# GRU input projections: first-half products accumulated in spare PSUM columns of the gate banks, with the tensor engine's turn reordered

A Trainium2 kernel in raw Bass, reviewed for correctness before it was run.

## The reference

~~~python
import numpy as np
import jax
import jax.numpy as jnp
def _softmax(x, axis=-1):
    return jax.nn.softmax(x, axis=axis)
def _gelu(x):
    return jax.nn.gelu(x, approximate=True)
def _silu(x):
    return jax.nn.silu(x)
def _sigmoid(x):
    return jax.nn.sigmoid(x)
def _layernorm(x, axis=-1, eps=1e-05):
    m = jnp.mean(x, axis=axis, keepdims=True)
    v = jnp.var(x, axis=axis, keepdims=True)
    return (x - m) / jnp.sqrt(v + eps)
def _scatter_add(tgt, idx, src, axis=0):
    return tgt.at[idx].add(src)
def _segment_sum(src, seg, n):
    return jax.ops.segment_sum(src, seg, n)
kernel_name = 'mk_cond_resid_d1_seqx_r2_73e926'
def setup_inputs(seed: int=0):
    np.random.seed(seed)
    _w = jnp.asarray
    def _rec_inputs():
        import jax
        import jax.numpy as jnp
        _rk = jax.random.key(seed)
        x = 0.0001044 + 1 * jax.random.normal(jax.random.fold_in(_rk, 1), (16, 512, 512), jnp.float32)
        _lenS = 512 - jax.random.randint(jax.random.fold_in(_rk, 7), (16,), 0, max(1, 512 // 4) + 1, jnp.int32)
        _lenS2 = 512 - jax.random.randint(jax.random.fold_in(_rk, 8), (16,), 0, max(1, 512 // 4) + 1, jnp.int32)
        cond_1024 = 0.00141218 + 0.997886 * jax.random.normal(jax.random.fold_in(_rk, 11), (16, 512), jnp.float32)
        return (x, cond_1024)
    x, cond_1024 = _rec_inputs()
    def _L0_cond_setup():
        import jax, jax.numpy as jnp
        import numpy as np
        B, T, C = (64, 256, 512)
        key = jax.random.key(seed)
        ks = jax.random.split(key, 17)
        s_in = 1.0 / np.sqrt(C)
        def lin(kw, kb, fan_in):
            s = 1.0 / np.sqrt(fan_in)
            W = jax.random.uniform(kw, (C, fan_in), jnp.float32, -s, s)
            b = jax.random.uniform(kb, (C,), jnp.float32, -s, s)
            return (W, b)
        Wxz, bxz = lin(ks[0], ks[1], C)
        Whz, bhz = lin(ks[2], ks[3], C)
        Wxr, bxr = lin(ks[4], ks[5], C)
        Whr, bhr = lin(ks[6], ks[7], C)
        Wxh, bxh = lin(ks[8], ks[9], C)
        Whh, bhh = lin(ks[10], ks[11], C)
        Whq, bhq = lin(ks[12], ks[13], C)
        X = jax.random.normal(ks[14], (B, T, C), jnp.float32)
        h0 = jax.random.normal(ks[15], (B, C), jnp.float32)
        return {'X': X, 'h0': h0, 'Wxz': Wxz, 'bxz': bxz, 'Whz': Whz, 'bhz': bhz, 'Wxr': Wxr, 'bxr': bxr, 'Whr': Whr, 'bhr': bhr, 'Wxh': Wxh, 'bxh': bxh, 'Whh': Whh, 'bhh': bhh, 'Whq': Whq, 'bhq': bhq}
    _L0_cond_all = _L0_cond_setup()
    _L0_cond_in = {k: v for k, v in _L0_cond_all.items() if k in ('Wxz', 'bxz', 'Whz', 'bhz', 'Wxr', 'bxr', 'Whr', 'bhr', 'Wxh', 'bxh', 'Whh', 'bhh', 'Whq', 'bhq')}
    del _L0_cond_all
    return {'x': x, 'cond_1024': cond_1024, 'L0_cond_Wxz': _L0_cond_in['Wxz'], 'L0_cond_bxz': _L0_cond_in['bxz'], 'L0_cond_Whz': _L0_cond_in['Whz'], 'L0_cond_bhz': _L0_cond_in['bhz'], 'L0_cond_Wxr': _L0_cond_in['Wxr'], 'L0_cond_bxr': _L0_cond_in['bxr'], 'L0_cond_Whr': _L0_cond_in['Whr'], 'L0_cond_bhr': _L0_cond_in['bhr'], 'L0_cond_Wxh': _L0_cond_in['Wxh'], 'L0_cond_bxh': _L0_cond_in['bxh'], 'L0_cond_Whh': _L0_cond_in['Whh'], 'L0_cond_bhh': _L0_cond_in['bhh'], 'L0_cond_Whq': _L0_cond_in['Whq'], 'L0_cond_bhq': _L0_cond_in['bhq']}
def reference(x, cond_1024, L0_cond_Wxz, L0_cond_bxz, L0_cond_Whz, L0_cond_bhz, L0_cond_Wxr, L0_cond_bxr, L0_cond_Whr, L0_cond_bhr, L0_cond_Wxh, L0_cond_bxh, L0_cond_Whh, L0_cond_bhh, L0_cond_Whq, L0_cond_bhq):
    import jax
    import jax.numpy as jnp
    def _L0_cond_ref(X, h0, Wxz, bxz, Whz, bhz, Wxr, bxr, Whr, bhr, Wxh, bxh, Whh, bhh, Whq, bhq):
        import jax, jax.numpy as jnp
        import numpy as np
        B, T, C = (64, 256, 512)
        Xz = jnp.einsum('btc,hc->tbh', X, Wxz) + bxz
        Xr = jnp.einsum('btc,hc->tbh', X, Wxr) + bxr
        Xh = jnp.einsum('btc,hc->tbh', X, Wxh) + bxh
        def step(H, xs):
            xz, xr, xh = xs
            Z = jax.nn.sigmoid(xz + H @ Whz.T + bhz)
            R = jax.nn.sigmoid(xr + H @ Whr.T + bhr)
            H_tilda = jnp.tanh(xh + R * H @ Whh.T + bhh)
            H_new = Z * H + (1.0 - Z) * H_tilda
            Y = H_new @ Whq.T + bhq
            return (H_new, Y)
        _, Ys = jax.lax.scan(step, h0, (Xz, Xr, Xh))
        return jnp.transpose(Ys, (1, 0, 2))
    x = x + _L0_cond_ref(x, cond_1024, L0_cond_Wxz, L0_cond_bxz, L0_cond_Whz, L0_cond_bhz, L0_cond_Wxr, L0_cond_bxr, L0_cond_Whr, L0_cond_bhr, L0_cond_Wxh, L0_cond_bxh, L0_cond_Whh, L0_cond_bhh, L0_cond_Whq, L0_cond_bhq)
    return x
_drawn_inputs = setup_inputs
def setup_inputs(seed=0):
    import zlib
    import numpy as np
    out = dict(_drawn_inputs(seed))
    spreads = {}
    factors = {'cond_1024': 3.353,
     'L0_cond_bxz': 22.801,
     'L0_cond_Whz': 4.098,
     'L0_cond_bhz': 24.378,
     'L0_cond_Wxr': 8.0,
     'L0_cond_bxr': 200.0,
     'L0_cond_Whr': 8.0,
     'L0_cond_bhr': 200.0,
     'L0_cond_bxh': 4.701,
     'L0_cond_bhh': 4.614}
    for name, (base, spread) in spreads.items():
        noise = np.random.default_rng([zlib.crc32(name.encode()), seed]).standard_normal(out[name].shape)
        drawn = base * np.exp(spread * noise) if base else spread * noise
        out[name] = jnp.asarray(drawn.astype(out[name].dtype))
    for name, factor in factors.items():
        out[name] = (out[name] * factor).astype(out[name].dtype)
    return out
~~~

## The kernel before

This version passed the check below.

~~~python
from contextlib import ExitStack
import concourse.bass as bass
from concourse import mybir
F32 = mybir.dt.float32
ALU = mybir.AluOpType
ACT = mybir.ActivationFunctionType
P = 128
G = 4
Q = 32
B = 16
C = G * P
R, Z, H = range(3)
PARTS = [(0, 1), (1, 2), (2, 4)]
N = len(PARTS)
def gru(nc, x_t, x_res, h0, w_x, w_h, w_q, b_gate, b_out, out):
    turns = x_t.shape[0]
    pairs = 2 * turns
    half = G // 2
    W = P + P // 2
    CW = G * W
    YW = P // 2
    with ExitStack() as ctx:
        def sb(name, shape):
            return ctx.enter_context(nc.sbuf_tensor(name, shape, F32))
        def bank(name, banks=1):
            return ctx.enter_context(nc.psum_tensor(name, [P, 512 * banks], F32))
        def sem(name):
            return ctx.enter_context(nc.semaphore(name))
        wx = [sb(f"wx_{n}", [P, G, CW]) for n in "vu"]
        wh = [sb(f"wh{g}", [P, G, C]) for g in range(3)]
        wq = sb("wq", [P, G, C])
        w_sum = [sb(f"t{n}", [P, half, CW]) for n in range(1, 5)]
        bias_in = sb("bias_in", [2, G, 2 * W])
        ones = sb("ones", [2, Q])
        bias_rows = sb("bias_rows", [P, 2, W])
        bias_out = sb("bias_out", [P, P])
        xr = sb("xr", [P, 2, G, Q])
        x_first = sb("x_first", [P, 2, G, Q])
        x_b1 = sb("x_b1", [P, half, Q])
        x_sum = {n: sb(f"s{n}", [P, half, Q]) for n in range(1, 5)}
        p16 = sb("p16", [P, W])
        p167 = sb("p167", [P, W])
        wq_sum = [sb(f"yt{n}", [P, half, G * YW]) for n in range(1, 5)]
        h_sum = {n: sb(f"ys{n}", [P, half, Q]) for n in range(1, 5)}
        q16 = sb("q16", [P, YW])
        q167 = sb("q167", [P, YW])
        bias_q = sb("bias_q", [P, 3 * YW])
        y_io = sb("y_io", [P, 2, P])
        scanned = sb("scanned", [P, 2, G, 3 * B, 2])
        states = scanned[:, :, :, :, 1]
        h0_in = sb("h0_in", [P, G, B])
        zeros = sb("zeros", [P, 512])
        scan_by = sb("scan_by", [P, G, B, 2])
        scan_on = sb("scan_on", [P, G, B, 2])
        z_not, cand, kept = scan_by[:, :, :, 1], scan_on[:, :, :, 0], scan_on[:, :, :, 1]
        reset_state = sb("reset_state", [P, G, 2 * B])
        pre_t = [sb(f"pre_t{g}", [P, G, Q]) for g in range(3)]
        r_gate = sb("r_gate", [P, G, B])
        z_gate = sb("z_gate", [P, G, B])
        gates = [bank(f"gates{a}", 2) for a in range(2)]
        y_bank = bank("y_bank")
        p16_bank = bank("p16_bank")
        p5_bank = bank("p5_bank")
        p7_bank = bank("p7_bank")
        zeros_ready = sem("zeros_ready")
        zeroed = sem("zeroed")
        wx_loaded = [sem("wv_loaded"), sem("wu_loaded")]
        wh_loaded = [sem(f"wh_loaded{g}") for g in range(3)]
        wq_loaded = sem("wq_loaded")
        bias_out_loaded = sem("bias_out_loaded")
        t_ready = [sem(f"t{n}_ready") for n in range(1, 5)]
        bias_loaded = sem("bias_loaded")
        biases_in = sem("biases_in")
        bias_ready = sem("bias_ready")
        h0_loaded = sem("h0_loaded")
        h0_ready = sem("h0_ready")
        ones_ready = sem("ones_ready")
        x_first_loaded = sem("x_first_loaded")
        p5_filled = sem("p5_filled")
        q_filled = sem("q_filled")
        y_filled = sem("y_filled")
        xr_loaded = sem("xr_loaded")
        xr_used = sem("xr_used")
        s1_ready = sem("s1_ready")
        s2_ready = sem("s2_ready")
        s4_ready = sem("s4_ready")
        s3_ready = sem("s3_ready")
        xb_loaded = sem("xb_loaded")
        xb_used = sem("xb_used")
        p1_done = sem("p1_done")
        p56_done = sem("p56_done")
        p7_done = sem("p7_done")
        p16_copied = sem("p16_copied")
        p167_ready = sem("p167_ready")
        va_put = sem("va_put")
        ua_put = sem("ua_put")
        vb_put = sem("vb_put")
        ub_put = sem("ub_put")
        yt_ready = [sem(f"yt{n}_ready") for n in range(1, 5)]
        bias_q_ready = sem("bias_q_ready")
        ys13_ready = sem("ys13_ready")
        ys2_ready = sem("ys2_ready")
        ys4_ready = sem("ys4_ready")
        q1_done = sem("q1_done")
        q2_done = sem("q2_done")
        q6_done = sem("q6_done")
        q57_done = sem("q57_done")
        q34_done = sem("q34_done")
        q16_copied = sem("q16_copied")
        q167_ready = sem("q167_ready")
        yv_a_put = sem("yv_a_put")
        y_u_put = sem("y_u_put")
        yv_b_put = sem("yv_b_put")
        y_loaded = [sem("y_loaded0"), sem("y_loaded1")]
        y_projected = sem("y_projected")
        y_added = sem("y_added")
        stored = [sem("stored0"), sem("stored1")]
        pre_done = [sem("r_pre_done"), sem("z_pre_done"), sem("h_pre_done")]
        r_turned = [sem(f"r_turned{h}") for h in range(N)]
        z_turned = sem("z_turned")
        h_turned = [sem(f"h_turned{h}") for h in range(N)]
        r_ready = [sem(f"r_ready{h}") for h in range(N)]
        z_ready = sem("z_ready")
        cand_ready = [sem(f"cand_ready{h}") for h in range(N)]
        reset_ready = [sem(f"reset_ready{h}") for h in range(N)]
        state_ready = [sem(f"state_ready{h}") for h in range(N)]
        block = ctx.enter_context(nc.Block())
        Z_AT = 512 - P
        R_AT = (512, 512 + W)
        H_AT = 512 + P // 2
        Q16_AT, Q5_AT, Q7_AT, Y_AT = 0, YW, 2 * YW, (3 * YW, 3 * YW + P)
        def flat(t):
            return t.rearrange("p m b -> p (m b)")
        def v_cols(par):
            return gates[par][:, Z_AT:Z_AT + W]
        def u_cols(par):
            return gates[par][:, H_AT:H_AT + W]
        def gate_rows(g, par, rows):
            if g == R:
                return gates[par][rows, 512:512 + 2 * W].rearrange("p (a c) -> p a c", a=2)[:, :, 0:P // 2]
            at = Z_AT if g == Z else H_AT
            return gates[par][rows, at:at + P]
        def gate_part(g, par, a, b):
            at = R_AT[a // half] - (a // half) * (P // 2) if g == R else Z_AT if g == Z else H_AT
            return gates[par][:, at + Q * a:at + Q * b]
        def state_before(c):
            par, s = divmod(c, 2)
            return states[:, 1 - par, :, 2 * B:3 * B] if s == 0 else states[:, par, :, B:2 * B]
        def turn_loop(eng, turn):
            turn(0, first=True, last=False)
            with eng.Fori(1, turns - 1) as i:
                turn(i, first=False, last=False)
            turn(turns - 1, first=False, last=True)
        @block.sync
        def _(sp):
            def load_xr(n):
                sp.dma_start(xr[:], x_t[n]).then_inc(xr_loaded, 16)
            def load_xb(n):
                sp.dma_start(x_b1[:], x_t[n][:, 1, half:G]).then_inc(xb_loaded, 16)
            def load_res(k, par):
                sp.dma_start(y_io[:, par], x_res[k]).then_inc(y_loaded[par], 16)
            def store(k, par):
                sp.wait_ge(y_added, k + 1)
                sp.dma_start(out[k], y_io[:, par]).then_inc(stored[par], 16)
            def turn(i, reload, last):
                if not last:
                    sp.wait_ge(xr_used, i)
                    sp.wait_ge(s3_ready, i)
                    load_xr(i + 1)
                if reload:
                    for par in range(2):
                        sp.wait_ge(stored[par], 16 * (i - 1))
                        load_res(2 * i - 2 + par, par)
                if not last:
                    sp.wait_ge(xb_used, i)
                    load_xb(i + 1)
                for par in range(2):
                    store(2 * i - 2 + par, par)
            sp.dma_start(x_first[:], x_t[0]).then_inc(x_first_loaded, 16)
            sp.dma_start(wx[0][:], w_x[0]).then_inc(wx_loaded[0], 16)
            sp.dma_start(h0_in[:], h0).then_inc(h0_loaded, 16)
            sp.dma_start(wx[1][:], w_x[1]).then_inc(wx_loaded[1], 16)
            for g in range(3):
                sp.dma_start(wh[g][:], w_h[g]).then_inc(wh_loaded[g], 16)
            load_xr(1)
            load_xb(1)
            sp.wait_ge(wh_loaded[H], 16)
            sp.dma_start(bias_out[:], b_out).then_inc(bias_out_loaded, 16)
            sp.dma_start(wq[:], w_q).then_inc(wq_loaded, 16)
            load_res(0, 0)
            load_res(1, 1)
            turn(1, reload=False, last=False)
            with sp.Fori(2, turns - 1) as i:
                turn(i, reload=True, last=False)
            turn(turns - 1, reload=True, last=True)
            for par in range(2):
                sp.wait_ge(stored[par], 16 * (turns - 1))
                load_res(pairs - 2 + par, par)
            for par in range(2):
                store(pairs - 2 + par, par)
            for par in range(2):
                sp.wait_ge(stored[par], 16 * turns)
        @block.gpsimd
        def _(pool):
            def sum_1(n):
                pool.wait_ge(xr_loaded, 16 * n)
                nc.gpsimd.tensor_tensor(x_sum[1][:], xr[:, 1, 0:half], xr[:, 1, half:G], ALU.add).then_inc(s1_ready, 1)
            def sum_2(n):
                pool.wait_ge(s1_ready, n)
                nc.gpsimd.tensor_tensor(x_sum[2][:], x_sum[1][:], xr[:, 0, 0:half], ALU.subtract).then_inc(s2_ready, 1)
            def sum_4(n):
                pool.wait_ge(s2_ready, n)
                nc.gpsimd.tensor_tensor(x_sum[4][:], xr[:, 0, half:G], x_sum[2][:], ALU.subtract).then_inc(s4_ready, 1)
            def sum_3():
                nc.gpsimd.tensor_tensor(x_sum[3][:], xr[:, 0, 0:half], xr[:, 1, 0:half], ALU.subtract
                                        ).then_inc(s3_ready, 1)
            def output_biases():
                pool.wait_ge(bias_out_loaded, 16)
                nc.gpsimd.tensor_copy(bias_q[:, 0:YW], bias_out[:, 0:YW])
                nc.gpsimd.tensor_tensor(bias_q[:, YW:2 * YW], bias_out[:, YW:P], bias_out[:, 0:YW], ALU.subtract)
                nc.gpsimd.memset(bias_q[:, 2 * YW:3 * YW], 0.0).then_inc(bias_q_ready, 1)
            def turn(i, first, last):
                if first:
                    output_biases()
                if not last:
                    pool.wait_ge(state_ready[N - 1], 4 * i + 2)
                    sum_1(i + 1)
                    pool.wait_ge(z_turned, 4 * i + 2)
                    sum_2(i + 1)
                    pool.wait_ge(z_turned, 4 * i + 3)
                    sum_3()
                    pool.wait_ge(z_turned, 4 * i + 4)
                    sum_4(i + 1)
            nc.gpsimd.memset(zeros[:], 0.0).then_inc(zeros_ready, 1)
            nc.gpsimd.memset(ones[:], 1.0).then_inc(ones_ready, 1)
            nc.gpsimd.memset(scanned[:], 0.0).then_inc(zeroed, 1)
            nc.gpsimd.memset(scan_by[:], 0.0).then_inc(zeroed, 1)
            nc.gpsimd.memset(reset_state[:], 0.0).then_inc(zeroed, 1)
            pool.wait_ge(zeroed, 3)
            pool.wait_ge(h0_loaded, 16)
            nc.gpsimd.tensor_copy(states[:, 1, :, 2 * B:3 * B], h0_in[:]).then_inc(h0_ready, 1)
            turn_loop(pool, turn)
        @block.tensor
        def _(pe):
            ALL, WIDE, NARROW = (0, W), (0, P), (P, W)
            def products(to, at, of, w, m, cols, start=False, stop=False):
                a, b = cols
                for j in range(G):
                    mm = nc.tensor.matmul(to[Q * j:Q * (j + 1), at + a:at + b], of[:, m, :], w[:, m, W * j + a:W * j + b],
                                          start=start, stop=stop, skip_group_check=True)
                return mm
            def y_product(at, of, w):
                for m in range(half):
                    for j in range(G):
                        mm = nc.tensor.matmul(y_bank[Q * j:Q * (j + 1), at:at + YW], of(m), w(m, j), start=False,
                                              stop=(m == half - 1), skip_group_check=True)
                return mm
            def state(par, part):
                return lambda m: states[:, par, part * half + m, B:3 * B]
            def state_sum(n):
                return lambda m: h_sum[n][:, m, :]
            def wq_part(part, col):
                return lambda m, j: wq[:, part * half + m, P * j + col:P * j + col + YW]
            def wq_of(n):
                return lambda m, j: wq_sum[n - 1][:, m, YW * j:YW * (j + 1)]
            def q1():
                y_product(Q16_AT, state(0, 0), wq_part(0, 0)).then_inc(q1_done, 1)
            def q2():
                y_product(Y_AT[0], state(0, 1), wq_part(1, 0)).then_inc(q2_done, 1)
            def q3():
                y_product(Y_AT[0] + YW, state_sum(4), wq_part(1, YW)).then_inc(q34_done, 1)
            def q4():
                y_product(Y_AT[1], state(1, 1), wq_of(4))
            def q5():
                y_product(Q5_AT, state_sum(1), wq_of(1)).then_inc(q57_done, 1)
            def q6():
                y_product(Q16_AT, state_sum(2), wq_of(2)).then_inc(q6_done, 1)
            def q7():
                y_product(Q7_AT, state_sum(3), wq_of(3))
            def project_y(par):
                to, at = ((p7_bank, 0), (y_bank, Y_AT[1]))[par]
                for m in range(G):
                    for h, (a, _) in enumerate(PARTS):
                        if m == a:
                            pe.wait_ge(state_ready[h], 2 * pairs - 1 + 2 * par)
                    for j in range(G):
                        mm = nc.tensor.matmul(to[Q * j:Q * (j + 1), at:at + P],
                                              states[:, par, m, B:3 * B], wq[:, m, P * j:P * (j + 1)], start=False,
                                              stop=(m == G - 1), skip_group_check=True)
                return mm
            def recur(g, i, c, first=False):
                t = 4 * i + c
                par, s = divmod(c, 2)
                if first and c == 0:
                    pe.wait_ge(wh_loaded[g], 16)
                for m in range(G):
                    for h, (a, _) in enumerate(PARTS):
                        if m == a and g == R:
                            pe.wait_ge(state_ready[h], t + 1)
                        if m == a and g == H:
                            pe.wait_ge(reset_ready[h], t + 1)
                    if g == H:
                        of = reset_state[:, m, B:2 * B] if s == 0 else reset_state[:, m, :]
                    else:
                        of = state_before(c)[:, m] if s == 0 else states[:, par, m, 0:2 * B]
                    rows = B if s == 0 else 2 * B
                    for j in range(G):
                        w = wh[g][:, m, P * j:P * (j + 1)]
                        if g == R:
                            w = w.rearrange("p (a c) -> p a c", a=2)
                        mm = nc.tensor.matmul(gate_rows(g, par, slice(Q * j, Q * j + rows)), of, w, start=False,
                                              stop=(m == G - 1), skip_group_check=True)
                mm.then_inc(pre_done[g], 1)
            def p1(m, cols):
                return products(p16_bank, 0, xr[:, 0, 0:half], wx[0][:, 0:half], m, cols,
                                start=(m == 0 and cols[0] == 0), stop=(m == half - 1))
            def p6(m, cols):
                return products(p16_bank, 0, x_sum[2], w_sum[1], m, cols, stop=(m == half - 1))
            def p5(m, cols):
                return products(p5_bank, 0, x_sum[1], w_sum[0], m, cols, stop=(m == half - 1))
            def p7(m, cols):
                return products(p7_bank, 0, x_sum[3], w_sum[2], m, cols, start=(m == 0 and cols[0] == 0),
                                stop=(m == half - 1))
            def p2(m, cols):
                return products(gates[0], Z_AT, xr[:, 0, half:G], wx[0][:, half:G], m, cols)
            def p3(m):
                return products(gates[0], H_AT, x_sum[4], wx[1][:, half:G], m, ALL)
            def p4(m, cols):
                return products(gates[1], Z_AT, x_b1, w_sum[3], m, cols)
            def keep_busy(count):
                for n in range(count):
                    j = n % G
                    nc.tensor.matmul(p7_bank[Q * j:Q * (j + 1), :], zeros[:, 0:Q], zeros[:], start=True, stop=True)
            def first_products(par, n):
                pe.wait_ge(wx_loaded[n], 16)
                for m in range(G):
                    if n == 1:
                        products(gates[par], H_AT, x_first[:, par], wx[1], m, ALL)
                    else:
                        for cols in (WIDE, NARROW):
                            products(gates[par], Z_AT, x_first[:, par], wx[0], m, cols)
            def turn(i, first, last):
                recur(R, i, 0, first)
                if first:
                    first_products(1, 1)
                recur(Z, i, 0, first)
                if not first:
                    pe.wait_ge(yt_ready[1], 1)
                    pe.wait_ge(ys2_ready, i)
                    q6()
                recur(H, i, 0, first)
                if not first:
                    pe.wait_ge(t_ready[2], 1)
                    pe.wait_ge(s3_ready, i)
                    p7(0, ALL)
                    p7(1, ALL).then_inc(p7_done, 1)
                    pe.wait_ge(yt_ready[2], 1)
                    pe.wait_ge(q16_copied, i)
                    q7()
                if not last:
                    pe.wait_ge(xr_loaded, 16 * (i + 1))
                    p1(0, ALL)
                recur(R, i, 1)
                recur(Z, i, 1)
                if not first:
                    q5()
                recur(H, i, 1)
                if not last:
                    p1(1, ALL).then_inc(p1_done, 1)
                if not first:
                    pe.wait_ge(xb_loaded, 16 * i)
                    pe.wait_ge(t_ready[3], 2)
                    pe.wait_ge(vb_put, i)
                    for m in range(half):
                        for cols in (WIDE, NARROW):
                            mm = p4(m, cols)
                    mm.then_inc(xb_used, 1)
                if not last:
                    if first:
                        pe.wait_ge(t_ready[0], 1)
                    pe.wait_ge(s1_ready, i + 1)
                    pe.wait_ge(p5_filled, i + 1)
                    p5(0, ALL)
                recur(R, i, 2)
                recur(Z, i, 2)
                if not first:
                    pe.wait_ge(yt_ready[3], 1)
                    if last:
                        pe.wait_ge(yv_b_put, i)
                    else:
                        pe.wait_ge(q_filled, i + 1)
                    q4()
                recur(H, i, 2)
                if not last:
                    if first:
                        pe.wait_ge(t_ready[1], 1)
                    pe.wait_ge(s2_ready, i + 1)
                    pe.wait_ge(va_put, i + 1)
                    p6(0, ALL)
                    p6(1, ALL)
                    p5(1, ALL).then_inc(p56_done, 1)
                if not first:
                    pe.wait_ge(ys4_ready, i)
                    q3()
                if not last:
                    if first:
                        pe.wait_ge(wq_loaded, 16)
                        pe.wait_ge(q_filled, 1)
                    q1()
                recur(R, i, 3)
                recur(Z, i, 3)
                if not last:
                    p2(0, WIDE)
                recur(H, i, 3)
                if last:
                    pe.wait_ge(y_filled, 2)
                    project_y(0).then_inc(y_projected, 1)
                else:
                    pe.wait_ge(ua_put, i + 1)
                    p2(0, NARROW)
                    for cols in (WIDE, NARROW):
                        p2(1, cols)
                    pe.wait_ge(s4_ready, i + 1)
                    for m in range(half):
                        mm = p3(m)
                    mm.then_inc(xr_used, 1)
                    pe.wait_ge(yv_a_put, i + 1)
                    q2()
            pe.wait_ge(zeros_ready, 1)
            for to in (y_bank, p5_bank):
                for j in range(G):
                    nc.tensor.matmul(to[Q * j:Q * (j + 1), :], zeros[:, 0:Q], zeros[:], start=True, stop=True)
            pe.wait_ge(ones_ready, 1)
            pe.wait_ge(bias_loaded, 16)
            for par in range(2):
                for at, cols in ((Z_AT, P), (512, 2 * P)):
                    for j in range(G):
                        mm = nc.tensor.matmul(gates[par][Q * j:Q * (j + 1), at:at + cols], ones[:],
                                              bias_in[:, j, at - Z_AT:at - Z_AT + cols], start=True, stop=True)
            mm.then_inc(biases_in, 1)
            keep_busy(4)
            pe.wait_ge(x_first_loaded, 16)
            first_products(0, 0)
            keep_busy(9)
            first_products(0, 1)
            pe.wait_ge(bias_ready, 1)
            first_products(1, 0)
            turn_loop(pe, turn)
            project_y(1).then_inc(y_projected, 1)
        @block.scalar
        def _(act):
            def fill_p5():
                nc.scalar.copy(p5_bank[:, 0:W], bias_rows[:, 1]).then_inc(p5_filled, 1)
            def fill_q():
                nc.scalar.copy(y_bank[:, 0:3 * YW], bias_q[:]).then_inc(q_filled, 1)
            def copy_q1(i):
                act.wait_ge(q1_done, i + 1)
                nc.scalar.copy(y_bank[:, Y_AT[0]:Y_AT[0] + YW], y_bank[:, Q16_AT:Q16_AT + YW]).then_inc(yv_a_put, 1)
            def copy_p16(n):
                act.wait_ge(p56_done, n)
                nc.scalar.copy(p16[:], p16_bank[:, 0:W]).then_inc(p16_copied, 1)
            def turn(i, first, last):
                for c in range(4):
                    t = 4 * i + c
                    mine = slice(B * (c % 2), B * (c % 2 + 1))
                    if c == 2:
                        if first:
                            act.wait_ge(bias_q_ready, 1)
                        else:
                            act.wait_ge(y_u_put, i)
                            nc.scalar.copy(y_bank[:, Y_AT[1]:Y_AT[1] + YW], q167[:]).then_inc(yv_b_put, 1)
                        if not last:
                            fill_q()
                    elif c == 3:
                        if not last:
                            copy_p16(i + 1)
                        if not first:
                            act.wait_ge(y_added, 2 * i)
                        if not last:
                            copy_q1(i)
                        else:
                            nc.scalar.copy(p7_bank[:, 0:P], bias_out[:]).then_inc(y_filled, 1)
                            nc.scalar.copy(y_bank[:, Y_AT[1]:Y_AT[1] + P], bias_out[:]).then_inc(y_filled, 1)
                    for h, (a, b) in enumerate(PARTS):
                        act.wait_ge(r_turned[h], t + 1)
                        nc.scalar.activation(r_gate[:, a:b], pre_t[R][:, a:b, mine], ACT.Sigmoid
                                             ).then_inc(r_ready[h], 1)
                    act.wait_ge(z_turned, t + 1)
                    nc.scalar.activation(z_not, pre_t[Z][:, :, mine], ACT.Sigmoid, scale=-1.0)
                    nc.scalar.activation(z_gate[:], pre_t[Z][:, :, mine], ACT.Sigmoid).then_inc(z_ready, 1)
                    if c == 0 and not first:
                        act.wait_ge(q6_done, i)
                        nc.scalar.copy(q16[:], y_bank[:, Q16_AT:Q16_AT + YW]).then_inc(q16_copied, 1)
                    elif c == 1 and not last:
                        if not first:
                            act.wait_ge(ub_put, i)
                        fill_p5()
                    for h, (a, b) in enumerate(PARTS):
                        act.wait_ge(h_turned[h], t + 1)
                        nc.scalar.activation(cand[:, a:b], pre_t[H][:, a:b, mine], ACT.Tanh
                                             ).then_inc(cand_ready[h], 1)
            act.dma_start(bias_in[:], b_gate).then_inc(bias_loaded, 16)
            act.wait_ge(biases_in, 1)
            nc.scalar.copy(bias_rows[:].rearrange("p a c -> p (a c)"), gates[1][:, Z_AT:Z_AT + 2 * W]
                           ).then_inc(bias_ready, 1)
            turn_loop(act, turn)
        @block.vector
        def _(dve):
            def turn_pre(g, par, part, done):
                a, b = part
                nc.vector.transpose(flat(pre_t[g][:, a:b]), gate_part(g, par, a, b)).then_inc(done, 1)
            def add_y(par, loads, y):
                dve.wait_ge(y_loaded[par], 16 * loads)
                nc.vector.tensor_tensor(y_io[:, par, :], y, y_io[:, par, :], ALU.add).then_inc(y_added, 1)
            def outputs(par):
                return y_bank[:, Y_AT[par]:Y_AT[par] + P]
            def state_sums(i):
                h_a0, h_a1, h_b0, h_b1 = (states[:, par, part * half:(part + 1) * half, B:3 * B]
                                          for par in range(2) for part in range(2))
                for h in range(N):
                    dve.wait_ge(state_ready[h], 4 * i + 1)
                nc.vector.tensor_tensor(h_sum[1][:], h_b0, h_b1, ALU.add)
                nc.vector.tensor_tensor(h_sum[3][:], h_a0, h_b0, ALU.subtract).then_inc(ys13_ready, 1)
                dve.wait_ge(ys13_ready, i)
                nc.vector.tensor_tensor(h_sum[2][:], h_sum[1][:], h_a0, ALU.subtract).then_inc(ys2_ready, 1)
                dve.wait_ge(ys2_ready, i)
                nc.vector.tensor_tensor(h_sum[4][:], h_a1, h_sum[2][:], ALU.subtract).then_inc(ys4_ready, 1)
            def put_y(i):
                q5, q7 = (y_bank[:, at:at + YW] for at in (Q5_AT, Q7_AT))
                dve.wait_ge(q16_copied, i)
                dve.wait_ge(q57_done, i)
                nc.vector.tensor_tensor(q167[:], q16[:], q7, ALU.add).then_inc(q167_ready, 1)
                nc.vector.tensor_tensor(y_bank[:, Y_AT[0] + YW:Y_AT[0] + P], q16[:], q5, ALU.add)
                dve.wait_ge(q167_ready, i)
                nc.vector.tensor_tensor(y_bank[:, Y_AT[1] + YW:Y_AT[1] + P], q167[:], q5, ALU.add).then_inc(y_u_put, 1)
            def put_va(n):
                dve.wait_ge(p1_done, n)
                nc.vector.tensor_tensor(v_cols(0), p16_bank[:, 0:W], bias_rows[:, 0], ALU.add).then_inc(va_put, 1)
            def put_ua(n):
                dve.wait_ge(p16_copied, n)
                nc.vector.tensor_tensor(u_cols(0), p16[:], p5_bank[:, 0:W], ALU.add).then_inc(ua_put, 1)
            def put_ub(n):
                dve.wait_ge(p7_done, n)
                nc.vector.tensor_tensor(p167[:], p16[:], p7_bank[:, 0:W], ALU.add).then_inc(p167_ready, 1)
                dve.wait_ge(p167_ready, n)
                nc.vector.tensor_tensor(u_cols(1), p167[:], p5_bank[:, 0:W], ALU.add).then_inc(ub_put, 1)
            def output_weight_sums(first, last):
                low, high = (wq[:].rearrange("p m (j c) -> p m j c", j=G)[:, :, :, c:c + YW] for c in (0, YW))
                t = [w[:].rearrange("p m (j c) -> p m j c", j=G) for w in wq_sum]
                operands = (high[:, 0:half], low[:, 0:half]), (high[:, half:G], t[0]), (high[:, half:G], high[:, 0:half]), \
                    (low[:, half:G], t[1])
                for n in range(first - 1, last):
                    if n % 2 == 1:
                        dve.wait_ge(yt_ready[n // 2], 1)
                    nc.vector.tensor_tensor(t[n], *operands[n], ALU.subtract).then_inc(yt_ready[n], 1)
            def put_vb():
                nc.vector.tensor_tensor(v_cols(1), p167[:], bias_rows[:, 0], ALU.add).then_inc(vb_put, 1)
            def renew(t, h, par, s):
                a, b = PARTS[h]
                dve.wait_ge(cand_ready[h], t + 1)
                for m in range(a, b):
                    mm = nc.vector.tensor_tensor_scan(
                        scanned[:, par, m, (1 + s) * B:(2 + s) * B, :].rearrange("p b k -> p (b k)"),
                        scan_by[:, m].rearrange("p b k -> p (b k)"), scan_on[:, m].rearrange("p b k -> p (b k)"),
                        0.0, ALU.mult, ALU.add)
                mm.then_inc(state_ready[h], 1)
            def add_t4(m):
                nc.vector.tensor_tensor(w_sum[3][:, m], wx[0][:, half + m], w_sum[1][:, m], ALU.subtract
                                        ).then_inc(t_ready[3], 1)
            def turn(i, first, last):
                for c in range(4):
                    t = 4 * i + c
                    par, s = divmod(c, 2)
                    old = state_before(c)
                    if c == 0 and not first:
                        state_sums(i)
                    elif c == 1 and not first:
                        put_ub(i)
                    elif c == 2 and first:
                        dve.wait_ge(wq_loaded, 16)
                        output_weight_sums(1, 2)
                    elif c == 2:
                        put_y(i)
                    elif c == 3:
                        if not first:
                            dve.wait_ge(q34_done, i)
                            if not last:
                                dve.wait_ge(q1_done, i + 1)
                            add_y(0, i, outputs(0))
                        if not last:
                            put_ua(i + 1)
                        if not first:
                            add_y(1, i, outputs(1))
                        if first:
                            output_weight_sums(3, 3)
                    dve.wait_ge(pre_done[R], t + 1)
                    for h in range(N):
                        turn_pre(R, par, PARTS[h], r_turned[h])
                    for h, (a, b) in enumerate(PARTS):
                        dve.wait_ge(r_ready[h], t + 1)
                        nc.vector.tensor_tensor(reset_state[:, a:b, B:2 * B], r_gate[:, a:b], old[:, a:b], ALU.mult
                                                ).then_inc(reset_ready[h], 1)
                    if first and c == 0:
                        nc.vector.tensor_tensor(w_sum[2][:], wx[1][:, half:G], wx[1][:, 0:half], ALU.subtract
                                                ).then_inc(t_ready[2], 1)
                        dve.wait_ge(t_ready[1], 1)
                        add_t4(0)
                    dve.wait_ge(pre_done[Z], t + 1)
                    turn_pre(Z, par, (0, G), z_turned)
                    if c == 1 and not first:
                        put_vb()
                    elif c == 3 and first:
                        output_weight_sums(4, 4)
                    elif c == 2 and not last:
                        put_va(i + 1)
                    dve.wait_ge(z_ready, t + 1)
                    nc.vector.tensor_tensor(kept, z_gate[:], old, ALU.mult)
                    if first and c == 1:
                        add_t4(1)
                    dve.wait_ge(pre_done[H], t + 1)
                    for h in range(N):
                        turn_pre(H, par, PARTS[h], h_turned[h])
                    for h in range(N):
                        renew(t, h, par, s)
            dve.wait_ge(bias_ready, 1)
            dve.wait_ge(wx_loaded[0], 16)
            dve.wait_ge(wx_loaded[1], 16)
            nc.vector.tensor_tensor(w_sum[0][:], wx[1][:, 0:half], wx[0][:, 0:half], ALU.subtract
                                    ).then_inc(t_ready[0], 1)
            dve.wait_ge(t_ready[0], 1)
            nc.vector.tensor_tensor(w_sum[1][:], wx[1][:, half:G], w_sum[0][:], ALU.subtract).then_inc(t_ready[1], 1)
            dve.wait_ge(h0_ready, 1)
            for h in range(N):
                dve.sem_inc(state_ready[h], 1)
            turn_loop(dve, turn)
            dve.wait_ge(y_projected, 1)
            add_y(0, turns, p7_bank[:, 0:P])
            dve.wait_ge(y_projected, 2)
            add_y(1, turns, outputs(1))
_W = "L0_cond_"
def kernel(**inputs):
    import numpy as _np
    import concourse.bacc as _bacc
    from concourse import mybir as _mybir
    from concourse.bass_utils import run_bass_kernel_spmd as _run
    x = _np.asarray(inputs["x"])
    batch, steps, chans = x.shape
    pairs = steps // 2
    def by_block(v):
        return v.reshape(*v.shape[:-1], G, Q, G).swapaxes(-1, -2).reshape(v.shape)
    def weight(name, blocked):
        w = _np.asarray(inputs[_W + name]).T.reshape(P, G, C)
        return by_block(w) if blocked else w
    def bias(name):
        return _np.asarray(inputs[_W + name])
    def in_vu(r, z, h):
        r, z, h = (v.reshape(*v.shape[:-1], G, P) for v in (r, z, h))
        return _np.concatenate([z, r[..., :P // 2], h, r[..., P // 2:]], axis=-1)
    def in_rows(v):
        return _np.repeat(v.reshape(G, -1), Q, axis=0)
    data = {
        "x_t": x.reshape(batch, pairs // 2, 2, 2, P, G).transpose(1, 4, 2, 5, 3, 0).reshape(pairs // 2, P, 2, G, Q),
        "x_res": x.reshape(batch, pairs, 2, G, P).transpose(1, 3, 2, 0, 4).reshape(pairs, P, P),
        "h0": _np.asarray(inputs["cond_1024"]).T.reshape(P, G, batch),
        "b_gate": _np.stack([in_vu(*(by_block(bias(a + g)) for g in "rzh")) for a in ("bx", "bh")]),
        "b_out": in_rows(bias("bhq")),
        "w_q": weight("Whq", False),
    }
    vu = in_vu(*(weight("Wx" + g, True) for g in "rzh"))
    for n, part in zip("vu", _np.split(vu, 2, axis=-1)):
        data["w_x" + n] = part.reshape(P, G, -1)
    for g in "rzh":
        data["w_h" + g] = weight("Wh" + g, True)
    nc = _bacc.Bacc("TRN2", target_bir_lowering=False, num_devices=1)
    arrays, a = {}, {}
    for name, v in data.items():
        v = _np.ascontiguousarray(v)
        arrays[f"in_{name}"] = v
        a[name] = nc.dram_tensor(f"in_{name}", v.shape, _mybir.dt.from_np(v.dtype), kind="ExternalInput").ap()
    out = nc.dram_tensor("out", (pairs, P, P), _mybir.dt.float32, kind="ExternalOutput").ap()
    gru(nc, a["x_t"], a["x_res"], a["h0"], [a["w_x" + n] for n in "vu"], [a["w_h" + g] for g in "rzh"], a["w_q"],
        a["b_gate"], a["b_out"], out)
    r = _run(nc, [arrays], core_ids=[0])
    y = _np.asarray(r.results[0]["out"]).reshape(pairs, G, 2, batch, P)
    return _np.ascontiguousarray(y.transpose(3, 0, 2, 1, 4)).reshape(batch, steps, chans)
~~~

## The change

The products p2 and p4 no longer accumulate directly into the live gate columns. They go into a free 192-column region (`X_AT`) of the same two-bank gate tensors. ScalarE seeds that region with the p1 result or the bias, and VectorE later adds it into `v_cols`. Each product then fits one bank and needs no WIDE/NARROW split, and p1, p2 and p4 can be issued earlier in the turn, and p7 at the end of the turn before, to fill gaps in the recurrence. The bias matmul is widened so that the new columns start with their written-bits set.

~~~diff
--- before.py
+++ after.py
@@ -29,9 +29,9 @@
         wx = [sb(f"wx_{n}", [P, G, CW]) for n in "vu"]
         wh = [sb(f"wh{g}", [P, G, C]) for g in range(3)]
         wq = sb("wq", [P, G, C])
         w_sum = [sb(f"t{n}", [P, half, CW]) for n in range(1, 5)]
-        bias_in = sb("bias_in", [2, G, 2 * W])
+        bias_in = sb("bias_in", [2, G, 3 * W])
         ones = sb("ones", [2, Q])
         bias_rows = sb("bias_rows", [P, 2, W])
         bias_out = sb("bias_out", [P, P])
         xr = sb("xr", [P, 2, G, Q])
@@ -79,16 +79,18 @@
         p5_filled = sem("p5_filled")
         q_filled = sem("q_filled")
         y_filled = sem("y_filled")
         xr_loaded = sem("xr_loaded")
-        xr_used = sem("xr_used")
         s1_ready = sem("s1_ready")
         s2_ready = sem("s2_ready")
         s4_ready = sem("s4_ready")
         s3_ready = sem("s3_ready")
         xb_loaded = sem("xb_loaded")
-        xb_used = sem("xb_used")
+        xa_filled = sem("xa_filled")
+        xb_filled = sem("xb_filled")
         p1_done = sem("p1_done")
+        p2_done = sem("p2_done")
+        p4_done = sem("p4_done")
         p56_done = sem("p56_done")
         p7_done = sem("p7_done")
         p16_copied = sem("p16_copied")
         p167_ready = sem("p167_ready")
@@ -125,15 +127,18 @@
         reset_ready = [sem(f"reset_ready{h}") for h in range(N)]
         state_ready = [sem(f"state_ready{h}") for h in range(N)]
         block = ctx.enter_context(nc.Block())
         Z_AT = 512 - P
+        X_AT = Z_AT - W
         R_AT = (512, 512 + W)
         H_AT = 512 + P // 2
         Q16_AT, Q5_AT, Q7_AT, Y_AT = 0, YW, 2 * YW, (3 * YW, 3 * YW + P)
         def flat(t):
             return t.rearrange("p m b -> p (m b)")
         def v_cols(par):
             return gates[par][:, Z_AT:Z_AT + W]
+        def x_cols(par):
+            return gates[par][:, X_AT:X_AT + W]
         def u_cols(par):
             return gates[par][:, H_AT:H_AT + W]
         def gate_rows(g, par, rows):
             if g == R:
@@ -163,17 +168,17 @@
                 sp.wait_ge(y_added, k + 1)
                 sp.dma_start(out[k], y_io[:, par]).then_inc(stored[par], 16)
             def turn(i, reload, last):
                 if not last:
-                    sp.wait_ge(xr_used, i)
-                    sp.wait_ge(s3_ready, i)
+                    sp.wait_ge(p2_done, i)
+                    sp.wait_ge(s4_ready, i)
                     load_xr(i + 1)
                 if reload:
                     for par in range(2):
                         sp.wait_ge(stored[par], 16 * (i - 1))
                         load_res(2 * i - 2 + par, par)
                 if not last:
-                    sp.wait_ge(xb_used, i)
+                    sp.wait_ge(p4_done, i)
                     load_xb(i + 1)
                 for par in range(2):
                     store(2 * i - 2 + par, par)
             sp.dma_start(x_first[:], x_t[0]).then_inc(x_first_loaded, 16)
@@ -242,9 +247,9 @@
             turn_loop(pool, turn)
         @block.tensor
         def _(pe):
             ALL, WIDE, NARROW = (0, W), (0, P), (P, W)
-            def products(to, at, of, w, m, cols, start=False, stop=False):
+            def products(to, at, of, w, m, cols=ALL, start=False, stop=False):
                 a, b = cols
                 for j in range(G):
                     mm = nc.tensor.matmul(to[Q * j:Q * (j + 1), at + a:at + b], of[:, m, :], w[:, m, W * j + a:W * j + b],
                                           start=start, stop=stop, skip_group_check=True)
@@ -310,33 +315,32 @@
                             w = w.rearrange("p (a c) -> p a c", a=2)
                         mm = nc.tensor.matmul(gate_rows(g, par, slice(Q * j, Q * j + rows)), of, w, start=False,
                                               stop=(m == G - 1), skip_group_check=True)
                 mm.then_inc(pre_done[g], 1)
-            def p1(m, cols):
-                return products(p16_bank, 0, xr[:, 0, 0:half], wx[0][:, 0:half], m, cols,
-                                start=(m == 0 and cols[0] == 0), stop=(m == half - 1))
-            def p6(m, cols):
-                return products(p16_bank, 0, x_sum[2], w_sum[1], m, cols, stop=(m == half - 1))
-            def p5(m, cols):
-                return products(p5_bank, 0, x_sum[1], w_sum[0], m, cols, stop=(m == half - 1))
-            def p7(m, cols):
-                return products(p7_bank, 0, x_sum[3], w_sum[2], m, cols, start=(m == 0 and cols[0] == 0),
+            def p1(m):
+                return products(p16_bank, 0, xr[:, 0, 0:half], wx[0][:, 0:half], m, start=(m == 0),
                                 stop=(m == half - 1))
-            def p2(m, cols):
-                return products(gates[0], Z_AT, xr[:, 0, half:G], wx[0][:, half:G], m, cols)
+            def p6(m):
+                return products(p16_bank, 0, x_sum[2], w_sum[1], m, stop=(m == half - 1))
+            def p5(m):
+                return products(p5_bank, 0, x_sum[1], w_sum[0], m, stop=(m == half - 1))
+            def p7(m):
+                return products(p7_bank, 0, x_sum[3], w_sum[2], m, start=(m == 0), stop=(m == half - 1))
+            def p2(m):
+                return products(gates[0], X_AT, xr[:, 0, half:G], wx[0][:, half:G], m, stop=(m == half - 1))
             def p3(m):
-                return products(gates[0], H_AT, x_sum[4], wx[1][:, half:G], m, ALL)
-            def p4(m, cols):
-                return products(gates[1], Z_AT, x_b1, w_sum[3], m, cols)
+                return products(gates[0], H_AT, x_sum[4], wx[1][:, half:G], m)
+            def p4(m):
+                return products(gates[1], X_AT, x_b1, w_sum[3], m, stop=(m == half - 1))
             def keep_busy(count):
                 for n in range(count):
                     j = n % G
                     nc.tensor.matmul(p7_bank[Q * j:Q * (j + 1), :], zeros[:, 0:Q], zeros[:], start=True, stop=True)
             def first_products(par, n):
                 pe.wait_ge(wx_loaded[n], 16)
                 for m in range(G):
                     if n == 1:
-                        products(gates[par], H_AT, x_first[:, par], wx[1], m, ALL)
+                        products(gates[par], H_AT, x_first[:, par], wx[1], m)
                     else:
                         for cols in (WIDE, NARROW):
                             products(gates[par], Z_AT, x_first[:, par], wx[0], m, cols)
             def turn(i, first, last):
@@ -348,40 +352,39 @@
                     pe.wait_ge(yt_ready[1], 1)
                     pe.wait_ge(ys2_ready, i)
                     q6()
                 recur(H, i, 0, first)
+                if not last:
+                    pe.wait_ge(xr_loaded, 16 * (i + 1))
+                    p1(0)
+                    p1(1).then_inc(p1_done, 1)
                 if not first:
-                    pe.wait_ge(t_ready[2], 1)
-                    pe.wait_ge(s3_ready, i)
-                    p7(0, ALL)
-                    p7(1, ALL).then_inc(p7_done, 1)
+                    pe.wait_ge(xb_loaded, 16 * i)
+                    pe.wait_ge(t_ready[3], 2)
+                    pe.wait_ge(xb_filled, i)
+                    p4(0)
+                    p4(1).then_inc(p4_done, 1)
+                recur(R, i, 1)
+                if not last:
+                    pe.wait_ge(xa_filled, i + 1)
+                recur(Z, i, 1)
+                if not first:
                     pe.wait_ge(yt_ready[2], 1)
                     pe.wait_ge(q16_copied, i)
                     q7()
-                if not last:
-                    pe.wait_ge(xr_loaded, 16 * (i + 1))
-                    p1(0, ALL)
-                recur(R, i, 1)
-                recur(Z, i, 1)
+                recur(H, i, 1)
                 if not first:
                     q5()
-                recur(H, i, 1)
-                if not last:
-                    p1(1, ALL).then_inc(p1_done, 1)
-                if not first:
-                    pe.wait_ge(xb_loaded, 16 * i)
-                    pe.wait_ge(t_ready[3], 2)
-                    pe.wait_ge(vb_put, i)
-                    for m in range(half):
-                        for cols in (WIDE, NARROW):
-                            mm = p4(m, cols)
-                    mm.then_inc(xb_used, 1)
-                if not last:
+                if not last:
+                    p2(0)
+                    p2(1).then_inc(p2_done, 1)
                     if first:
                         pe.wait_ge(t_ready[0], 1)
                     pe.wait_ge(s1_ready, i + 1)
                     pe.wait_ge(p5_filled, i + 1)
-                    p5(0, ALL)
+                    p5(0)
+                if not first:
+                    pe.wait_ge(vb_put, i)
                 recur(R, i, 2)
                 recur(Z, i, 2)
                 if not first:
                     pe.wait_ge(yt_ready[3], 1)
@@ -395,11 +398,11 @@
                     if first:
                         pe.wait_ge(t_ready[1], 1)
                     pe.wait_ge(s2_ready, i + 1)
                     pe.wait_ge(va_put, i + 1)
-                    p6(0, ALL)
-                    p6(1, ALL)
-                    p5(1, ALL).then_inc(p56_done, 1)
+                    p6(0)
+                    p6(1)
+                    p5(1).then_inc(p56_done, 1)
                 if not first:
                     pe.wait_ge(ys4_ready, i)
                     q3()
                 if not last:
@@ -409,35 +412,35 @@
                     q1()
                 recur(R, i, 3)
                 recur(Z, i, 3)
                 if not last:
-                    p2(0, WIDE)
+                    pe.wait_ge(yv_a_put, i + 1)
+                    q2()
                 recur(H, i, 3)
                 if last:
                     pe.wait_ge(y_filled, 2)
                     project_y(0).then_inc(y_projected, 1)
                 else:
+                    if first:
+                        pe.wait_ge(t_ready[2], 1)
+                    pe.wait_ge(s3_ready, i + 1)
+                    p7(0)
+                    p7(1).then_inc(p7_done, 1)
                     pe.wait_ge(ua_put, i + 1)
-                    p2(0, NARROW)
-                    for cols in (WIDE, NARROW):
-                        p2(1, cols)
                     pe.wait_ge(s4_ready, i + 1)
-                    for m in range(half):
-                        mm = p3(m)
-                    mm.then_inc(xr_used, 1)
-                    pe.wait_ge(yv_a_put, i + 1)
-                    q2()
+                    p3(0)
+                    p3(1)
             pe.wait_ge(zeros_ready, 1)
             for to in (y_bank, p5_bank):
                 for j in range(G):
                     nc.tensor.matmul(to[Q * j:Q * (j + 1), :], zeros[:, 0:Q], zeros[:], start=True, stop=True)
             pe.wait_ge(ones_ready, 1)
             pe.wait_ge(bias_loaded, 16)
             for par in range(2):
-                for at, cols in ((Z_AT, P), (512, 2 * P)):
+                for at, cols in ((X_AT, W + P), (512, 2 * P)):
                     for j in range(G):
                         mm = nc.tensor.matmul(gates[par][Q * j:Q * (j + 1), at:at + cols], ones[:],
-                                              bias_in[:, j, at - Z_AT:at - Z_AT + cols], start=True, stop=True)
+                                              bias_in[:, j, at - X_AT:at - X_AT + cols], start=True, stop=True)
             mm.then_inc(biases_in, 1)
             keep_busy(4)
             pe.wait_ge(x_first_loaded, 16)
             first_products(0, 0)
@@ -462,9 +465,14 @@
             def turn(i, first, last):
                 for c in range(4):
                     t = 4 * i + c
                     mine = slice(B * (c % 2), B * (c % 2 + 1))
-                    if c == 2:
+                    if c == 0 and not first:
+                        nc.scalar.copy(x_cols(1), bias_rows[:, 0]).then_inc(xb_filled, 1)
+                    elif c == 1 and not last:
+                        act.wait_ge(p1_done, i + 1)
+                        nc.scalar.copy(x_cols(0), p16_bank[:, 0:W]).then_inc(xa_filled, 1)
+                    elif c == 2:
                         if first:
                             act.wait_ge(bias_q_ready, 1)
                         else:
                             act.wait_ge(y_u_put, i)
@@ -533,10 +541,10 @@
                 nc.vector.tensor_tensor(y_bank[:, Y_AT[0] + YW:Y_AT[0] + P], q16[:], q5, ALU.add)
                 dve.wait_ge(q167_ready, i)
                 nc.vector.tensor_tensor(y_bank[:, Y_AT[1] + YW:Y_AT[1] + P], q167[:], q5, ALU.add).then_inc(y_u_put, 1)
             def put_va(n):
-                dve.wait_ge(p1_done, n)
-                nc.vector.tensor_tensor(v_cols(0), p16_bank[:, 0:W], bias_rows[:, 0], ALU.add).then_inc(va_put, 1)
+                dve.wait_ge(p2_done, n)
+                nc.vector.tensor_tensor(v_cols(0), x_cols(0), bias_rows[:, 0], ALU.add).then_inc(va_put, 1)
             def put_ua(n):
                 dve.wait_ge(p16_copied, n)
                 nc.vector.tensor_tensor(u_cols(0), p16[:], p5_bank[:, 0:W], ALU.add).then_inc(ua_put, 1)
             def put_ub(n):
@@ -552,10 +560,11 @@
                 for n in range(first - 1, last):
                     if n % 2 == 1:
                         dve.wait_ge(yt_ready[n // 2], 1)
                     nc.vector.tensor_tensor(t[n], *operands[n], ALU.subtract).then_inc(yt_ready[n], 1)
-            def put_vb():
-                nc.vector.tensor_tensor(v_cols(1), p167[:], bias_rows[:, 0], ALU.add).then_inc(vb_put, 1)
+            def put_vb(n):
+                dve.wait_ge(p4_done, n)
+                nc.vector.tensor_tensor(v_cols(1), p167[:], x_cols(1), ALU.add).then_inc(vb_put, 1)
             def renew(t, h, par, s):
                 a, b = PARTS[h]
                 dve.wait_ge(cand_ready[h], t + 1)
                 for m in range(a, b):
@@ -607,9 +616,9 @@
                         add_t4(0)
                     dve.wait_ge(pre_done[Z], t + 1)
                     turn_pre(Z, par, (0, G), z_turned)
                     if c == 1 and not first:
-                        put_vb()
+                        put_vb(i)
                     elif c == 3 and first:
                         output_weight_sums(4, 4)
                     elif c == 2 and not last:
                         put_va(i + 1)
@@ -655,15 +664,17 @@
         return _np.asarray(inputs[_W + name])
     def in_vu(r, z, h):
         r, z, h = (v.reshape(*v.shape[:-1], G, P) for v in (r, z, h))
         return _np.concatenate([z, r[..., :P // 2], h, r[..., P // 2:]], axis=-1)
+    def in_vvu(v):
+        return _np.concatenate([v[..., :v.shape[-1] // 2], v], axis=-1)
     def in_rows(v):
         return _np.repeat(v.reshape(G, -1), Q, axis=0)
     data = {
         "x_t": x.reshape(batch, pairs // 2, 2, 2, P, G).transpose(1, 4, 2, 5, 3, 0).reshape(pairs // 2, P, 2, G, Q),
         "x_res": x.reshape(batch, pairs, 2, G, P).transpose(1, 3, 2, 0, 4).reshape(pairs, P, P),
         "h0": _np.asarray(inputs["cond_1024"]).T.reshape(P, G, batch),
-        "b_gate": _np.stack([in_vu(*(by_block(bias(a + g)) for g in "rzh")) for a in ("bx", "bh")]),
+        "b_gate": _np.stack([in_vvu(in_vu(*(by_block(bias(a + g)) for g in "rzh"))) for a in ("bx", "bh")]),
         "b_out": in_rows(bias("bhq")),
         "w_q": weight("Whq", False),
     }
     vu = in_vu(*(weight("Wx" + g, True) for g in "rzh"))
~~~

## The check

The check is the build for the chip, then a run in the instruction-level simulator with its race detector on. The run must end, and the outputs must be finite and agree with the reference within bounds. The ways it can end:

A. it passes
B. a data race: two accesses to the same memory (SBUF, PSUM or DRAM) that nothing orders, a PSUM bank conflict among them
C. a semaphore race: a wait that different increments can meet, or an increment or clear that is not ordered with a wait and can change what the wait sees
D. deadlock or hang: instructions wait on each other for ever, whether the build finds the cycle, the simulator stops, or the run times out
E. NaN or inf turns up in an output or on the way
F. wrong values: finite, but they differ from the reference by more than the check allows
G. a read of memory that was never written or still holds another tile's data, or an access out of bounds
H. the build refuses the kernel: no space, an operand or instruction that the hardware rules do not allow, or a check of the builder such as low-precision accumulation
I. the chip stops the program with an error

## The review, before the run

**Layout.** `Z_AT` = 384 and `X_AT` = 192, so `x_cols` is 192..383 and Z is 384..511. Both lie in the first 2 KiB bank of `gates[par]`. R and H lie in the second bank (512..767). Every access to `x_cols` therefore shares a bank and all four quadrants with Z.

**Written-bits and bias.** The `(X_AT, W + P)` matmul covers 192..511 with `start=True`. `in_vvu` gives 192 + 384 = 576 = 3W columns, which matches `bias_in`. Later matmuls there use `start=False`, so p2 and p4 add onto the ScalarE seeds. Safe.

**Algebra.** va = p1 + p2 + bias and vb = p167 + bias + p4, as before. Each VectorE add has one PSUM input. Safe.

**`p16_bank`.** p1 signals `p1_done`, ScalarE copies and signals `xa_filled`, and PE waits for it. p6 follows `va_put`. Safe.

**`x_cols(1)`.** ScalarE fills it in c=0 of turn i, after the c=3 turns of `gates[1]`. p4 waits `xb_filled` i, `put_vb` waits `p4_done` i, and R at c=2 waits `vb_put` i. Safe.

**`x_cols(0)` fill.** ScalarE has already waited for `z_turned` of c=0. PE waits `xa_filled` before `recur(Z, i, 1)`, so the ScalarE write and the Z matmuls are apart. Safe.

**`xr`.** `load_xr(i + 1)` waits `p2_done` i, which covers p1 and p2, and `s4_ready` i, which covers all four Pool sums by queue order. `load_xb` waits `p4_done`. Safe.

**p7.** It now runs at the end of turn i for n = i+1 and waits `s3_ready` i+1. `put_ub(i)` in the next turn waits `p7_done` i. Its old reader of `p7_bank` ran at c=1, ahead of `vb_put`. Safe.

**`y_bank`.** q2 waits `yv_a_put` i+1, which ScalarE gives only after `y_added` 2i. q7 waits `q16_copied`. q5 is still the last before `q57_done`. Safe.

**Deadlock.** `xa_filled` needs p1, issued before R1. `p4_done` and `p2_done` precede their VectorE waits. `yv_a_put` needs q1 and `add_y`, both fed by earlier PE work. No cycle was found. The counts of `xa_filled`, `xb_filled`, `p2_done` and `p4_done` are one per turn, from one engine each.

**Least trusted: p2 directly after `recur(H, i, 1)`.** p2 writes `gates[0]` columns 192..383. In the same step VectorE runs `turn_pre(Z, par, (0, G), z_turned)`, reading `gates[0]` columns 384..511 of the same bank.

VectorE's order at c=1 is: turn R, write `reset_state` and signal `reset_ready`, wait `pre_done[Z]`, then turn Z. PE's last wait before p2 is `reset_ready[h]` ≥ 4i+2 inside H1, and VectorE signals that before the Z turn. q5 between them has no wait, and q7's `q16_copied` belongs to c=0.

The first PE waits that would imply `z_turned` 4i+2 are `p5_filled` i+1 (ScalarE reaches `fill_p5` only after it) and, after turn 0, `vb_put`. Both come after p2. So nothing orders the PE write against the VectorE read, from turn 0 on.

The Trainium skill's PSUM page says a TensorE write and a VectorE read in one bank and quadrant collide even at disjoint columns. The older code kept that rule with semaphores: p2 was split so that only its first-bank part ran ahead of `ua_put`, and `add_y` waits `q1_done` although the columns differ. H beside the Z turn was legal because H is in the second bank; p2 is not.

In time, eight H matmuls follow the last `reset_ready`, so the Z turn probably ends first. A detector that looks only at actual overlap could let this through; one that asks for an ordering will not.

**Chances.** A 20, B 73, C 1, D 2, E 0.5, F 1.5, G 1, H 0.5, I 0.5.

Forecast: B

## The result

The version failed with a data race.

~~~text
PsumBankConflict: PSUM bank conflict (core 0): PE WRITE(gates0) and the earlier DVE READ(gates0) both use PSUM bank 0, partitions 0-31, and nothing orders them: the earlier instruction is DVE instruction #26 and engine PE is only synchronized with DVE instructions through #25. Two engines may not access one 2048-byte PSUM bank within the same 32-partition quadrant at the same time, reads included and whether or not their bytes overlap (here partitions 0-127 on DVE and 0-31 on PE): the bank is one single-ported RAM per partition and the hardware does not arbitrate. On trn2 the NEFF runs to completion and NRT reports TRAINIUM_NC_ERROR_TYPE_PSUM_COLLISION (NRT_EXEC_COMPLETED_WITH_ERR, code 1004), a colliding read can return corrupted data and a colliding Activation or DVE write is mostly dropped; measured for every pairing of a PE write, an Activation read or write and a DVE read or write in one block, clean across quadrants and across banks. Order the two with a semaphore wait, or put them on different banks. (neuron-cc's scheduler fences such pairs, in a pass concourse does not run; Tile serializes the accesses to each PSUM bank.)
Prior Instruction I-1613 : DVE StreamTranspose wait:S[z_pre_done]>=2 out=[dt.float32@pre_t1_set:[[128, 128], [1, 128]]] in=[dt.float32@gates0_set+384:[[1024, 128], [1, 128]]]  update:S[z_turned]++1
Current Instruction I-461 :  PE Matmult out=[dt.float32@gates0_set+192:[[1024, 32], [1, 192]]] in=[dt.float32@wx_v_set+1536:[[3072, 128], [1, 192]], dt.float32@xr_set+64:[[256, 128], [1, 32]]] start_tensor_calc=False stop_tensor_calc=False tile_size=(128, 32) tile_position=(0, 0) 
~~~

## The repair

A later version passed the same check. Against the failing version:

~~~diff
--- before.py
+++ after.py
@@ -375,6 +375,7 @@
                 if not first:
                     q5()
                 if not last:
+                    pe.wait_ge(z_turned, 4 * i + 2)
                     p2(0)
                     p2(1).then_inc(p2_done, 1)
                     if first:
~~~

## Why

**The two instructions.** The tool's DVE instruction waits `S[z_pre_done]>=2`, reads `gates0_set+384` over 128 columns and increments `z_turned`. It is `turn_pre(Z, par, (0, G), z_turned)` at t = 1, that is c = 1 of turn 0, since VectorE waits `pre_done[Z]` for t + 1.

The PE matmul writes `gates0_set+192`, 192 columns on 32 rows. Its operands are `wx_v_set+1536`, which is 2 · `CW` = 2 · 768, and `xr_set+64`, which is 2 · `Q`. It is `p2(0)` with j = 0, in turn 0.

**Why they share a bank.** `X_AT = Z_AT - W` is 384 − 192 = 192. Columns 192..383 and the Z columns 384..511 both lie in the first 512 fp32 columns of `gates[0]`. No bytes overlap, but the bank and the quadrants are the same.

**Why nothing orders them.** At c = 1 VectorE runs three R transposes, three `reset_state` products, then the Z transpose. PE's last wait on VectorE before `p2(0)` is `reset_ready[h]` ≥ 2, inside `recur(H, i, 1)`. In turn 0 the calls `q7()` and `q5()` are skipped, so `p2(0)` follows that recurrence directly.

The tool's numbers fit:
- Before turn 0 there are 2 data instructions (`w_sum[0]` and `w_sum[1]`), the waits and the `sem_inc` calls left out.
- At c = 0 there are 3 + 3 + 1 + 1 + 1 + 1 + 3 + 4 = 17.
- At c = 1 the three transposes and three products make 6.

The last reset product is therefore #25 and the Z transpose is #26. PE "is only synchronized with DVE instructions through #25".

`recur(Z, i, 1)` orders the other way only: VectorE waits for PE through `pre_done[Z]`. The later wait `p5_filled` i + 1 would imply that the Z transpose is done, because ScalarE passes `act.wait_ge(z_turned, t + 1)` before `fill_p5()`. That wait stands after `p2`.

**What the change disturbed.** Before it, `p2` ran at c = 3, when the recurrence used `gates[1]`. It also came after the `va_put` wait of c = 2, and VectorE issues `put_va` after the c = 1 Z transpose. The move to c = 1 put `p2` beside a live reader of the same tensor's first bank.

**The repair.** `pe.wait_ge(z_turned, 4 * i + 2)` before `p2(0)` removes the conflict. `z_turned` rises once per step, from the Z transpose itself, so 4i + 2 is reached when step 4i + 1's transpose has completed. The formula covers every turn in which `p2` runs.

This orders the real accesses, so it is a cure and not a way round the check. It adds no cycle: the transpose needs only `pre_done[Z]`, whose matmuls PE issued before `recur(H, i, 1)`, and no VectorE step ahead of it waits for `p2`. VectorE's H transposes can still run beside `p2`, but they read columns from 576 up, in the second bank.

The repair is this one line. The wider `bias_in`, `in_vvu`, the `xa_filled` and `xb_filled` seeds, the moved `p4`, `p7` and `q2`, and the new DMA waits stand unchanged in the version that passed, so they were not the fault.

**Not settled.** The message shows turn 0 only. That later turns had the same gap follows from the code: there PE also waits `q16_copied` i, which belongs to c = 0. Placing `p2` after the `p5_filled` wait should order the pair too (not run). What the added wait costs in time is not shown.

## On a chip

It can do harm: the Trainium skill's PSUM page reports that a TensorE write overlapping a VectorE read in one bank and quadrant raises the collision error even at disjoint columns, and that the read mostly returns wrong data while the run ends with status 1004. Whether the two would overlap in time here is not shown, since eight H matmuls stand between the last `reset_ready` wait and `p2`.

## The review in hindsight

The review was right in letter, place and pair. The deciding step was to find PE's last wait on VectorE before `p2` and compare it with VectorE's program order: "PE's last wait before p2 is `reset_ready[h]` ≥ 4i+2 inside H1, and VectorE signals that before the Z turn." That is the tool's #25 against #26. It also checked which later waits would have implied the order and saw that both come after `p2`.

One remark gives a doubtful reason for the split, though the ordering it points to is real: the NARROW part lies in the second bank, where `put_ua` writes. It says of the older code that "p2 was split so that only its first-bank part ran ahead of `ua_put`". The WIDE/NARROW split was needed in any case, because `v_cols` spans 384..575 and crosses the bank edge at 512; `p4` and `first_products` had the same split without `ua_put`. What kept the old `p2` clear of the Z transpose was its place at c = 3, after the `va_put` wait. The forecast did not rest on this remark.

## What to carry to other kernels

When a matmul is moved earlier, or its output goes to spare columns of a PSUM tensor already in use, list every VectorE and ScalarE access to that bank and quadrant around the new place, disjoint columns included. For such an access, a wait that follows the matmul in program order, or a wait by the other engine on earlier tensor engine work, does not help. For each access that must come after the matmul, check that the other engine waits, directly or through a third engine, on the matmul itself or on later tensor engine work.
